# A change to a kernel

A Trainium2 kernel in raw Bass. Each change is traced through the code before it is run; then its result is given, and at the end why.

## The inputs

The reference program's inputs, by name, type and shape:

~~~text
x: float32 [16, 128, 128]
cond_1024: float32 [16, 128]
fside_BxSx3_0: float32 [16, 128, 3]
L0_cond_norm1_w: float32 [128]
L0_cond_qkv_w: float32 [384, 128]
L0_cond_q_norm_w: float32 [8]
L0_cond_k_norm_w: float32 [8]
L0_cond_proj_w: float32 [128, 128]
L0_cond_proj_b: float32 [128]
L0_cond_norm2_w: float32 [128]
L0_cond_w1: float32 [341, 128]
L0_cond_w3: float32 [341, 128]
L0_cond_w2: float32 [128, 341]
L0_cond_ada_w: float32 [768, 128]
L0_cond_ada_b: float32 [768]
L1_cond_norm_g: float32 [128]
L1_cond_norm_b: float32 [128]
L1_cond_Wq: float32 [128, 128]
L1_cond_bq: float32 [128]
L1_cond_Wk: float32 [128, 128]
L1_cond_bk: float32 [128]
L1_cond_Wv: float32 [128, 128]
L1_cond_bv: float32 [128]
L1_cond_emb_W: float32 [128, 256]
L1_cond_emb_b: float32 [256]
L1_cond_sn_g: float32 [128]
L1_cond_sn_b: float32 [128]
L1_cond_out_W: float32 [128, 128]
L1_cond_out_b: float32 [128]
~~~

## The kernel

This version passes the check below. Parts that the changes do not touch are left out, as marked.

~~~python
import math
import numpy as np
import concourse.bass as bass
from concourse import mybir
from concourse.alu_op_type import AluOpType as ALU
from contextlib import ExitStack
F32 = mybir.dt.float32
BF16 = mybir.dt.bfloat16
I32 = mybir.dt.int32
ACT = mybir.ActivationFunctionType
X_AXIS = mybir.AxisListType.X
B, T, D = 16, 128, 128
H = 16
DH = D // H
ROPE = DH // 6 * 6
AXES = ROPE // 2
FFN = int(2 * (4 * D) / 3)
FC = -(-FFN // 128)
LAST = FFN - (FC - 1) * 128
UNIT = 2
U = B // UNIT
PARTS3 = 3
ROWS3 = 32 * PARTS3
PADDED = 16
ROUNDS = 2
NC = 4
VSTEP = 32
VSIDE = 272
VCOLS = 544
NKB, NVP, NXS, NQK = 4, 8, 4, 4
EPS0, EPS1 = 1e-6, 1e-5
SCALE = DH ** -0.5
MAGIC = 0x5F3759DF
ROUND = 1.5 * 2.0 ** 23
TWO_PI_A = 6.28125
TWO_PI_B = float(np.float32(round((2 * math.pi - TWO_PI_A) * 2 ** 21) / 2 ** 21))
TWO_PI_C = 2 * math.pi - TWO_PI_A - TWO_PI_B
PI_BELOW = 3.1415925
A1, S1, G1, GB1, A2, S2, G2, A3, S3, NMOD = range(10)
R_ADA, R_N1, R_PB, R_N2, R_NG, R_NB, R_BK, R_EB, R_SG, R_SB, NROW = 0, 6, 7, 8, 9, 10, 11, 12, 14, 15, 16
FIRST_ROWS = 7
HEAD_B, MID_B, EARLY = 4, 8, 2
FIFTH6, FIVE4, THREE2 = -5.0 / 3.0, 1.25, 1.5
FRONT_B = 6
TBL = 4 * DH
LAST_A, LAST_POOL = B + 2, B - 4
CD_STEPS = U + 9
def is_seq(b):
    return not isinstance(b, int) or 0 <= b < B
def wait(eng, sem, value):
    if not isinstance(value, int) or value > 0:
        eng.wait_ge(sem, value)
def at(t, k):
    return isinstance(t, int) and t == k
def is_unit(u):
    return not isinstance(u, int) or 0 <= u < U
def dit_then_linear_attention(nc, x, cond, pos, norm1_w, qkv_w, q_norm_w, k_norm_w, proj_w, proj_b,
                              norm2_w, w1, w3, w2, ada_w, ada_b, norm_g, norm_b, Wq, bq, Wk, bk, Wv,
                              bv, emb_W, emb_b, sn_g, sn_b, out_W, out_b, out):
    ctx = ExitStack()
    with ctx:
        def sb(name, shape, dt=F32):
            return ctx.enter_context(nc.sbuf_tensor(name, shape, dt))
        def sem(name):
            return ctx.enter_context(nc.semaphore(name))
        ident = sb("ident", [128, 128])
        ones = sb("ones", [1, 128])
        blocks = sb("blocks", [128, 128])
        windows = sb("windows", [128, 2, 8])
        pmask = sb("pmask", [128, 2])
        rowmask = sb("rowmask", [128, 1])
        xin = sb("xin", [128, B, D])
        cond_n = sb("cond_n", [B, D])
        params_a = sb("params_a", [FIRST_ROWS, D])
        params_b = sb("params_b", [NROW - FIRST_ROWS, D])
        bqv = sb("bqv", [1, 3 * D])
        posn = sb("posn", [128, B * AXES])
        qkw = sb("qkw", [128, 2, DH])
        qkw_row = sb("qkw_row", [1, 2 * DH])
        qkv_n = sb("qkv_n", [128, 3, D])
        proj_n = sb("proj_n", [128, D])
        w1_n = sb("w1_n", [128, FC, D])
        w3_n = sb("w3_n", [128, FC, D])
        w2_n = sb("w2_n", [128, FC * 128])
        ada_n = sb("ada_n", [128, 6, D])
        emb_n = sb("emb_n", [128, 2 * D])
        lin_n = sb("lin_n", [128, 3, D])
        outw_n = sb("outw_n", [128, D])
        adaT = sb("adaT", [128, 6 * D])
        qkvT = sb("qkvT", [128, 3 * D])
        projT = sb("projT", [128, D])
        w1T = sb("w1T", [128, FC * 128])
        w3T = sb("w3T", [128, FC * 128])
        w2T = sb("w2T", [128, FC, D])
        lin = sb("lin", [128, 3, D])
        outw = sb("outw", [128, D])
        nbb = sb("nbb", [128, 128])
        bias_qvo = sb("bias_qvo", [128, 3 * D])
        bias_high = sb("bias_high", [128, 3 * D], BF16)
        bias_mid = sb("bias_mid", [128, 3 * D], BF16)
        bias_rest = sb("bias_rest", [128, 3 * D])
        bias_parts = sb("bias_parts", [ROWS3, 3 * D], BF16)
        share = sb("share", [ROWS3, 128], BF16)
        centre = sb("centre", [128, 128])
        linc = sb("linc", [128, 3, D])
        minus_half = sb("minus_half", [128, MID_B])
        gate = sb("gate", [128, B, D])
        bias_k = sb("bias_k", [128, 1])
        par = sb("par", [128, NROW])
        condT = sb("condT", [128, B])
        csilu = sb("csilu", [128, B])
        ctanh = sb("ctanh", [128, B])
        modr = sb("modr", [128, 6, B])
        embr = sb("embr", [128, 2, B])
        mods = sb("mods", [128, B, NMOD])
        ang = sb("ang", [128, 3, B * AXES])
        sincos = sb("sincos", [128, 3, B, AXES])
        turns = sb("turns", [128, B * AXES])
        rope = sb("rope", [128, B, TBL])
        res = sb("res", [128, B, D])
        big = res
        ms = sb("ms", [128, B])
        rstd_x = sb("rstd_x", [128, B])
        def many(name, count, *shape):
            return [sb(f"{name}{p}", [128, *shape]) for p in range(count)]
        xs = many("xs", NXS, D)
        hT = many("hT", 2, T)
        qk = many("qk", NQK, 2 * H, DH)
        sq = many("sq", 2, 2 * H, DH)
        nms = many("nms", 2, 2, 2 * H)
        ns = many("ns", 2, 2, 2 * H)
        ny = many("ny", 2, 2, 2 * H)
        nt = sb("nt", [128, 2, 2 * H])
        nw = sb("nw", [128, 2, 2 * H])
        nt_early = sb("nt_early", [128, 2, 2 * H])
        nw_early = sb("nw_early", [128, 2, 2 * H])
        three_halves = sb("three_halves", [128, 2, 2 * H])
        partner = many("partner", 2, 2 * H, ROPE)
        rot = many("rot", 2, 2 * H, DH)
        qkpad = many("qkpad", NKB, 2, H, PADDED)
        kBD = many("kBD", NKB, 2, 2, T)
        qTs = many("qTs", 2, 2, T)
        qTm = many("qTm", 2, 2, T)
        probs = many("probs", NC, 2, 2, T)
        vpad = many("vpad", NVP, VCOLS)
        oT4 = sb("oT4", [128, 2 * T])
        rsum = sb("rsum", [128, H])
        o = sb("o", [128, H, DH])
        oT = sb("oT", [128, T])
        pr = sb("pr", [128, T])
        x1 = sb("x1", [128, B, D])
        def two(name, *shape):
            return [sb(f"{name}{p}", [128, *shape]) for p in range(2)]
        rstd1 = sb("rstd1", [128, B])
        squares1 = sb("squares1", [128, B, 2])
        spread1 = sb("spread1", [128, B])
        ms1 = sb("ms1", [128, B])
        xs2 = two("xs2", UNIT, D)
        hT2 = two("hT2", UNIT, T)
        th = [sb(f"th{c}", [128, UNIT * T]) for c in range(FC)]
        yg = [sb(f"yg{c}", [128, UNIT * T]) for c in range(FC)]
        ff = [sb(f"ff{c}", [128, UNIT * T]) for c in range(FC)]
        fg = sb("fg", [128, UNIT, T])
        x2 = sb("x2", [128, B, D])
        bn = sb("bn", [128, B, 6])
        bn2 = sb("bn2", [128, B, 6])
        mv2 = sb("mv2", [128, B, 2])
        var2 = sb("var2", [128, B])
        rstd2 = sb("rstd2", [128, B])
        xs3 = two("xs3", UNIT, D)
        hT3 = two("hT3", UNIT, T)
        kmax = sb("kmax", [128, UNIT])
        knb = two("knb", UNIT)
# ... lines 174 to 181 left out
        qrec = two("qrec", UNIT, H)
        nmr3 = sb("nmr3", [128, B])
        qxT = two("qxT", UNIT, T)
        cx = two("cx", UNIT, D)
        y = sb("y", [128, B, D])
        bn3 = sb("bn3", [128, B, 6])
        mv3 = sb("mv3", [128, B, 2])
        var3 = sb("var3", [128, B])
        rstd3 = sb("rstd3", [128, B])
        xs4 = two("xs4", UNIT, D)
        hT4 = two("hT4", UNIT, T)
        th4 = two("th4", UNIT * T)
        hs = two("hs", UNIT * T)
        gated = two("gated", UNIT, D)
        bank = [ctx.enter_context(nc.psum_tensor(f"bank{i}", [128, 512], F32)) for i in range(8)]
        S_BANK, E_BANK, T_BANK, P_BANK, O_BANK, W_BANK = (0, 1), (2, 3), 4, 5, 6, 7
        GU_BANK, F_BANK, FT_BANK, X_BANK = (0, 1, 4), 2, 3, 7
        XC_BANK, QV_BANK, K_BANK, KT_BANK, CTX_BANK, QT_BANK, Y_BANK, XD_BANK, OUT_BANK = 7, 5, 6, 0, 1, 4, 2, 3, 0
# ... lines 200 to 284 left out
        c_xs = sem("c_xs")
        c_xsT = sem("c_xsT")
        c_hT = sem("c_hT")
        c_qv = sem("c_qv")
        c_k = sem("c_k")
# ... lines 290 to 302 left out
        c_ctx = sem("c_ctx")
        c_krec = sem("c_krec")
        c_cx = sem("c_cx")
        c_yp = sem("c_yp")
        c_y = sem("c_y")
        c_bn = sem("c_bn")
        c_mv = sem("c_mv")
        d_var = sem("d_var")
        d_rstd = sem("d_rstd")
        d_nmr = sem("d_nmr")
        d_xs = sem("d_xs")
        d_xsT = sem("d_xsT")
        d_hT = sem("d_hT")
        d_th = sem("d_th")
        d_hs = sem("d_hs")
        d_op = sem("d_op")
        d_gated = sem("d_gated")
        ld_gate = sem("ld_gate")
        NEWT, SEED, EARLY_NEWT = 10, 3, 7
        N_FIRST, N_SMALL, N_W, N_REST = 16 * 3, 16 * 8, 16 * 5, 16 * 8
        N_CONSTS = 10
        N_ROPE, N_ROPE_V = 8, 4
        P_COND, P_ADA1, P_MOD, P_QKV, P_ADA, P_MODS, P_PAR, P_W1, P_W3, P_W2, P_BIAS, P_LIN = range(1, 13)
        A_SQUARE, A_QKV, A_MID, A_SIN, A_ADA, A_W1, A_W3, A_TANH, A_DONE, A_SQUARES, A_OUTW = 1, 2, 3, 4, 5, 6, 7, 8, 10, 18, 19
        V_COND, V_ADA1, V_MS, V_MOD, V_QKW, V_ANG, V_MSMID, V_MODR, V_MODS, V_LIN, V_BIAS, V_DONE = (
            2, 3, 5, 8, 9, 18, 20, 22, 27, 31, 37, 38)
        block = ctx.enter_context(nc.Block())
        def heads(tile):
            return tile.rearrange("p (s h) d -> p s h d", s=2)
        def table(b, kind):
            return rope[:, b, 2 * DH * kind:2 * DH * (kind + 1)].rearrange("p (s d) -> p s d", s=2)
        def rope_part(eng, q, s, sm):
            own, other = s * DH, 2 * DH + s * DH
            for k in range(2):
                w_own = qkw[:, s:s + 1, k:ROPE:2].to_broadcast([128, B, AXES])
                w_other = qkw[:, s:s + 1, 1 - k:ROPE:2].to_broadcast([128, B, AXES])
                q.tensor_tensor(rope[:, :, own + k:own + ROPE:2], sincos[:, 1, :, :], w_own, ALU.mult).then_inc(sm, 1)
                signed = sincos[:, 0, :, :] if k else sincos[:, 2, :, :]
                q.tensor_tensor(rope[:, :, other + k:other + ROPE:2], signed, w_other, ALU.mult).then_inc(sm, 1)
        def score_bank(b, r, i):
            return bank[(E_BANK if b < EARLY and r == 1 else S_BANK)[i]]
        def scored(b, r, i):
            if b < EARLY:
                return ((s_s0, s_s1), (h_s0, h_s1))[r][i], b + 1
            return (s_s0, s_s1)[i], ROUNDS * b + r - 1
        def front_bank(b):
            return bank[O_BANK if b < FRONT_B and b % 2 else W_BANK]
        def pair(u):
            return slice(u * UNIT, (u + 1) * UNIT)
        def dyn_pair(u):
            return bass.ds(u * UNIT, UNIT)
        def flat(t_):
            return t_[:, :, :].rearrange("p u t -> p (u t)")
        def column(u, j, col):
            return mods[:, bass.ds(u * UNIT + j, 1), col:col + 1].rearrange("p a f -> p (a f)")
        def c_range():
            return range(CD_STEPS)
        def blocks_gpsimd(g):
            q = nc.gpsimd
            def wide(t_, u):
                return t_[:, pair(u)].unsqueeze(2).to_broadcast([128, UNIT, D])
            def split_biases():
                g.wait_ge(pv_v, V_BIAS)
                q.tensor_copy(bias_high[:, :], bias_qvo[:, :]).then_inc(c_bias, 1)
                g.wait_ge(c_bias, 1)
                q.tensor_tensor(bias_rest[:, :], bias_qvo[:, :], bias_high[:, :], ALU.subtract).then_inc(c_bias, 1)
                g.wait_ge(c_bias, 2)
                q.tensor_copy(bias_mid[:, :], bias_rest[:, :]).then_inc(c_bias, 1)
                q.tensor_copy(bias_parts[0:32, :], bias_high[0:32, :]).then_inc(c_bias, 1)
                g.wait_ge(c_bias, 4)
                q.tensor_copy(bias_parts[32:64, :], bias_mid[32:64, :]).then_inc(c_bias, 1)
                g.wait_ge(c_bias, 5)
                q.tensor_tensor(bias_parts[64:96, :], bias_rest[64:96, :], bias_mid[64:96, :], ALU.subtract).then_inc(c_bias, 1)
                g.wait_ge(c_bias, 6)
            def rms1(u):
                n, cols = 6 * u, pair(u)
                g.wait_ge(s_bn, UNIT * u + UNIT)
                q.tensor_tensor(squares1[:, cols, :], bn[:, cols, 1:6:3], bn[:, cols, 1:6:3], ALU.mult).then_inc(b_ms, 1)
                q.tensor_tensor(spread1[:, cols], bn[:, cols, 2], bn[:, cols, 5], ALU.add).then_inc(b_ms, 1)
                g.wait_ge(b_ms, n + 1)
                q.tensor_tensor(ms1[:, cols], squares1[:, cols, 0], squares1[:, cols, 1], ALU.add).then_inc(b_ms, 1)
                g.wait_ge(b_ms, n + 2)
                q.tensor_scalar(spread1[:, cols], spread1[:, cols], 1.0 / D, EPS0, ALU.mult, ALU.add).then_inc(b_ms, 1)
                g.wait_ge(b_ms, n + 3)
                q.tensor_scalar(ms1[:, cols], ms1[:, cols], 0.5, 0.0, ALU.mult, ALU.add).then_inc(b_ms, 1)
                g.wait_ge(b_ms, n + 5)
                q.tensor_tensor(ms1[:, cols], ms1[:, cols], spread1[:, cols], ALU.add).then_inc(b_ms, 1)
                g.wait_ge(b_ms, n + 6)
                q.tensor_tensor(rstd1[:, cols], ms1[:, cols], minus_half[:, 0:UNIT], ALU.pow).then_inc(b_rstd, 1)
            def std(u, ready, mv, var, added, rstd, made):
                g.wait_ge(ready, u + 1)
                q.tensor_scalar(var[:, pair(u)], mv[:, pair(u), 1], 1.0, EPS1, ALU.mult, ALU.add).then_inc(added, 1)
                g.wait_ge(added, u + 1)
                q.tensor_tensor(rstd[:, pair(u)], var[:, pair(u)], minus_half[:, 0:UNIT], ALU.pow).then_inc(made, 1)
            def std2(u):
                if is_unit(u):
                    std(u, b_mv, mv2, var2, c_var, rstd2, c_rstd)
            for u in range(U):
                if u == 2:
                    split_biases()
                rms1(u)
                g.wait_ge(b_rstd, u + 1)
                wait(g, b_xsT, u - 1)
                q.tensor_tensor(xs2[u % 2][:, :, :], x1[:, pair(u), :], wide(rstd1, u), ALU.mult).then_inc(b_xs, 1)
                std2(u - 4)
            std2(U - 4)
            std2(U - 3)
            for t in c_range():
                if t == 1:
                    std2(U - 2)
                if t == 2:
                    std2(U - 1)
                u = t - 3
                if is_unit(u):
                    g.wait_ge(c_qmax, u + 1)
                    wait(g, c_qe, u - 1)
                    q.tensor_tensor(qs[u % 2][:, :, :, :], qvb[u % 2][:, :, 0:D].rearrange("p u (h d) -> p u h d", d=DH),
                                    qmax[u % 2][:, :, :].unsqueeze(3).to_broadcast([128, UNIT, H, DH]), ALU.subtract).then_inc(c_qs, 1)
                u = t - 8
                if is_unit(u):
                    g.wait_ge(d_gated, u + 1)
                    q.tensor_tensor(res[:, pair(u), :], gated[u % 2][:, :, :], x2[:, pair(u), :], ALU.add).then_inc(s_res, 1)
                u = t - 5
                if is_unit(u):
                    g.wait_ge(c_mv, u + 1)
                    q.tensor_scalar(nmr3[:, pair(u)], mv3[:, pair(u), 0], -1.0, 0.0, ALU.mult, ALU.add)
                    std(u, c_mv, mv3, var3, d_var, rstd3, d_rstd)
                    g.wait_ge(d_rstd, u + 1)
                    q.tensor_tensor(nmr3[:, pair(u)], nmr3[:, pair(u)], rstd3[:, pair(u)], ALU.mult).then_inc(d_nmr, 1)
                u = t
                if is_unit(u):
                    g.wait_ge(c_rstd, u + 1)
                    wait(g, c_xsT, u - 1)
                    q.tensor_tensor(xs3[u % 2][:, :, :], x2[:, pair(u), :], wide(rstd2, u), ALU.mult).then_inc(c_xs, 1)
        def blocks_scalar(a, start=None):
            q = nc.scalar
            def modulated(dst, u, p, src, shift, scale):
                for j in range(UNIT):
                    last = q.activation(dst[p][:, j, :], src[:, j * T:(j + 1) * T], ACT.Identity,
                                        bias=column(u, j, shift), scale=column(u, j, scale))
                return last
            def tanh(t, c):
                u = t + 1
                if is_unit(u):
                    a.wait_ge(b_gu, FC * u + c + 1)
                    wait(a, b_y, FC * (u - 1) + c + 1)
                    q.activation(th[c][:, :], bank[GU_BANK[c]][:, 0:UNIT * T], ACT.Tanh, scale=0.5).then_inc(b_th, 1)
            def b_first(t):
                tanh(t, 0)
            def b_input(t, p):
                if is_unit(t + 2):
                    a.wait_ge(b_xsT, t + 3)
                    wait(a, b_gu, FC * (t + 1))
                    modulated(hT2, t + 2, p, bank[X_BANK], S2, A2).then_inc(b_hT, 1)
            def b_rest(t):
                tanh(t, 1)
                tanh(t, 2)
            def b_step(t, p):
                b_first(t)
                b_input(t, p)
                b_rest(t)
            if start is None:
                return b_first, b_input, b_rest
            for t in range(start, U):
                b_step(t, t % 2)
            a.wait_ge(pv_v, V_BIAS)
            for t in c_range():
                u = t - 2
                if is_unit(u):
                    a.wait_ge(c_nb, u + 1)
                    wait(a, c_kxTp, u - 1)
                    for j in range(UNIT):
                        last = q.activation(kx[u % 2][:, j, :], bank[K_BANK][:, j * T:(j + 1) * T], ACT.Exp,
                                            bias=knb[u % 2][:, j:j + 1])
                    last.then_inc(c_kx, 1)
                u = t - 1
                if is_unit(u):
                    a.wait_ge(c_qv, u + 1)
                    wait(a, c_qmax, u - 1)
                    wait(a, c_qs, u - 1)
                    wait(a, c_ctx, u - 1)
                    q.activation(qvb[u % 2][:, :, 0:2 * D], bank[QV_BANK][:, :].rearrange("p (u f) -> p u f", f=2 * D),
                                 ACT.Copy).then_inc(c_qvb, 1)
                u = t - 3
                if is_unit(u):
                    a.wait_ge(c_qxTp, u + 1)
                    wait(a, c_yp, u - 1)
                    q.activation(flat(qxT[u % 2]), bank[QT_BANK][:, 0:UNIT * T], ACT.Copy).then_inc(c_qxT, 1)
                u = t - 2
                if is_unit(u):
                    a.wait_ge(c_qs, u + 1)
                    wait(a, c_qsum, u - 1)
                    wait(a, c_qxTp, u - 1)
                    q.activation(qe[u % 2][:, :, :, :].rearrange("p u h d -> p (u h d)"),
                                 qs[u % 2][:, :, :, :].rearrange("p u h d -> p (u h d)"), ACT.Exp).then_inc(c_qe, 1)
                u = t - 5
                if is_unit(u):
                    a.wait_ge(d_xsT, u + 1)
                    wait(a, d_hs, u - 1)
                    modulated(hT4, u, u % 2, bank[XD_BANK], S3, A3).then_inc(d_hT, 1)
                    a.wait_ge(d_hT, u + 1)
                    q.activation(th4[u % 2][:, :], flat(hT4[u % 2]), ACT.Tanh, scale=0.5).then_inc(d_th, 1)
                u = t - 2
                if is_unit(u):
                    a.wait_ge(c_kxTp, u + 1)
                    wait(a, c_ctx, u - 1)
                    q.activation(flat(kxT[u % 2]), bank[KT_BANK][:, 0:UNIT * D], ACT.Copy).then_inc(c_kxT, 1)
                u = t - 4
                if is_unit(u):
                    a.wait_ge(d_nmr, u + 1)
                    wait(a, d_xsT, u - 1)
                    for j in range(UNIT):
                        last = q.activation(xs4[u % 2][:, j, :], y[:, UNIT * u + j, :], ACT.Identity,
                                            bias=nmr3[:, UNIT * u + j:UNIT * u + j + 1], scale=rstd3[:, UNIT * u + j:UNIT * u + j + 1])
                    last.then_inc(d_xs, 1)
        def blocks_vector(v, start=None):
            q = nc.vector
            def gate_(t, c):
                u = t + 1
                if is_unit(u):
                    v.wait_ge(b_th, FC * u + c + 1)
                    q.scalar_tensor_tensor(yg[c][:, :], th[c][:, :], 1.0, bank[GU_BANK[c]][:, 0:UNIT * T], ALU.add,
                                           ALU.mult).then_inc(b_y, 1)
            def gated_(t, c):
                u = t + 1
                if is_unit(u):
                    v.wait_ge(b_y, FC * u + c + 1)
                    wait(v, b_fm, u)
                    q.tensor_tensor(ff[c][:, :], bank[GU_BANK[c]][:, UNIT * T:], yg[c][:, :], ALU.mult).then_inc(b_ff, 1)
            def b_fed(t):
                if is_unit(t):
                    v.wait_ge(b_fm, t + 1)
                    wait(v, b_fgT, t)
                    q.tensor_tensor(fg[:, :, :], bank[F_BANK][:, 0:UNIT * T].rearrange("p (u t) -> p u t", t=T),
                                    mods[:, dyn_pair(t), G2:G2 + 1].to_broadcast([128, UNIT, T]), ALU.mult).then_inc(b_fg, 1)
            def b_first(t):
                gate_(t, 0)
            def b_rest(t):
                gated_(t, 0)
                gate_(t, 1)
                gated_(t, 1)
                gate_(t, 2)
                if is_unit(t):
                    v.wait_ge(b_fgT, t + 1)
                    q.tensor_tensor(x2[:, dyn_pair(t), :], bank[FT_BANK][:, 0:UNIT * D].rearrange("p (u f) -> p u f", f=D),
                                    x1[:, dyn_pair(t), :], ALU.add).then_inc(b_x2, 1)
                    v.wait_ge(b_x2, t + 1)
                gated_(t, 2)
                if is_unit(t):
                    for j in range(UNIT):
                        last = q.bn_stats(bn2[:, UNIT * t + j, :], x2[:, UNIT * t + j, :])
                    last.then_inc(b_bn, 1)
                    v.wait_ge(b_bn, t + 1)
                    for j in range(UNIT):
                        last = q.bn_aggr(mv2[:, UNIT * t + j, :], bn2[:, UNIT * t + j, :])
                    last.then_inc(b_mv, 1)
            def b_step(t):
                b_fed(t)
                b_first(t)
                b_rest(t)
            if start is None:
                return b_fed, b_first, b_rest
            def c_step(t):
                u = t - 3
                if is_unit(u):
                    v.wait_ge(c_qsum, u + 1)
                    wait(v, c_y, u - 1)
                    q.reciprocal(qrec[u % 2][:, :, :].rearrange("p u h -> p (u h)"),
                                 qsum[:, :, :].rearrange("p u h -> p (u h)")).then_inc(c_qrec, 1)
                u = t - 2
                if is_unit(u):
                    v.wait_ge(c_qvb, u + 1)
                    wait(v, c_qs, u - 1)
                    q.tensor_reduce(qmax[u % 2][:, :, :], qvb[u % 2][:, :, 0:D].rearrange("p u (h d) -> p u h d", d=DH),
                                    X_AXIS, ALU.max).then_inc(c_qmax, 1)
                u = t - 6
                if is_unit(u):
                    v.wait_ge(d_th, u + 1)
                    wait(v, d_op, u - 1)
                    q.scalar_tensor_tensor(hs[u % 2][:, :], th4[u % 2][:, :], 1.0, flat(hT4[u % 2]), ALU.add,
                                           ALU.mult).then_inc(d_hs, 1)
                u = t - 4
                if is_unit(u):
                    v.wait_ge(c_y, u + 1)
                    for j in range(UNIT):
                        last = q.bn_stats(bn3[:, UNIT * u + j, :], y[:, UNIT * u + j, :])
                    last.then_inc(c_bn, 1)
                u = t - 3
                ctx_ = bank[CTX_BANK][:, 0:UNIT * (D + 1)].rearrange("p (u f) -> p u f", f=D + 1)
                if is_unit(u):
                    v.wait_ge(c_ctx, u + 1)
                    q.reciprocal(krec[:, :], ctx_[:, :, D:D + 1].rearrange("p u a -> p (u a)")).then_inc(c_krec, 1)
                u = t - 4
                if is_unit(u):
                    v.wait_ge(c_bn, u + 1)
                    for j in range(UNIT):
                        last = q.bn_aggr(mv3[:, UNIT * u + j, :], bn3[:, UNIT * u + j, :])
                    last.then_inc(c_mv, 1)
                u = t - 3
                if is_unit(u):
                    v.wait_ge(c_krec, u + 1)
                    wait(v, c_yp, u - 1)
                    for j in range(UNIT):
                        last = q.scalar_tensor_tensor(cx[u % 2][:, j, :], ctx_[:, j, 0:D], krec[:, j:j + 1],
                                                      blocks[:, :], ALU.mult, ALU.mult)
                    last.then_inc(c_cx, 1)
                u = t - 6
                if is_unit(u):
                    v.wait_ge(d_op, u + 1)
                    wait(v, s_res, u - 1)
                    if u == 0:
                        v.wait_ge(ld_gate, 16)
                    q.tensor_tensor(gated[u % 2][:, :, :], bank[OUT_BANK][:, 0:UNIT * D].rearrange("p (u f) -> p u f", f=D),
                                    gate[:, pair(u), :], ALU.mult).then_inc(d_gated, 1)
                u = t
                if is_unit(u):
                    v.wait_ge(c_xsT, u + 1)
                    wait(v, c_k, u - 1)
                    q.tensor_copy(flat(hT3[u % 2]), bank[XC_BANK][:, 0:UNIT * T]).then_inc(c_hT, 1)
                u = t - 1
                if is_unit(u):
                    v.wait_ge(c_k, u + 1)
                    q.tensor_reduce(kmax[:, :], bank[K_BANK][:, 0:UNIT * T].rearrange("p (u t) -> p u t", t=T),
                                    X_AXIS, ALU.max, negate=True).then_inc(c_km, 1)
                u = t - 2
                if is_unit(u):
                    v.wait_ge(c_qe, u + 1)
                    q.tensor_reduce(qsum[:, :, :], qe[u % 2][:, :, :, :], X_AXIS, ALU.add).then_inc(c_qsum, 1)
                u = t - 1
                if is_unit(u):
                    v.wait_ge(c_km, u + 1)
                    wait(v, c_kx, u - 1)
                    q.tensor_scalar(knb[u % 2][:, :], kmax[:, :], bias_k[:, 0:1], bias_k[:, 0:1], ALU.subtract,
                                    ALU.add).then_inc(c_nb, 1)
                u = t - 3
                if is_unit(u):
                    v.wait_ge(c_yp, u + 1)
                    v.wait_ge(c_qrec, u + 1)
                    q.tensor_tensor(y[:, pair(u), :].rearrange("p u (h d) -> p (u h) d", d=DH),
                                    bank[Y_BANK][:, 0:UNIT * D].rearrange("p (g d) -> p g d", d=DH),
                                    qrec[u % 2][:, :, :].rearrange("p u h -> p (u h)").unsqueeze(2).to_broadcast([128, UNIT * H, DH]),
                                    ALU.mult).then_inc(c_y, 1)
            for t in range(start, U):
                if t >= U - 1:
                    c_step(t - (U - 1))
                b_step(t)
            for t in c_range():
                if t >= 1:
                    c_step(t)
        def blocks_tensor(e, start=None):
            q = nc.tensor
            def turned(dst, src, sm):
                for j in range(UNIT):
                    last = q.transpose(dst[:, j * 128:(j + 1) * 128], src(j), ident[:, :])
                last.then_inc(sm, 1)
            def hidden(t, p, c):
                u = t + 1
                if is_unit(u):
                    if c == 0:
                        e.wait_ge(b_hT, u + 1)
                        if at(u, 0):
                            e.wait_ge(s_max, NC * B)
                            e.wait_ge(s_kq, B)
                            e.wait_ge(pv_v, V_DONE)
                    wait(e, b_ff, FC * (u - 1) + c + 1)
                    q.matmul(bank[GU_BANK[c]][:, 0:UNIT * T], w1T[:, c * 128:c * 128 + 128], flat(hT2[1 - p]), start=True, stop=True)
                    q.matmul(bank[GU_BANK[c]][:, UNIT * T:], w3T[:, c * 128:c * 128 + 128], flat(hT2[1 - p]), start=True,
                             stop=True).then_inc(b_gu, 1)
            def back(t, c):
                if is_unit(t):
                    e.wait_ge(b_ff, FC * t + c + 1)
                    if c == 0:
                        wait(e, b_fg, t)
                        if at(t, 0):
                            e.wait_ge(s_p, NC * B)
                    last = q.matmul(bank[F_BANK][:, 0:UNIT * T], w2T[:, c, :], ff[c][:, :], start=c == 0, stop=c == FC - 1)
                    if c == FC - 1:
                        last.then_inc(b_fm, 1)
            def b_first(t, p):
                back(t, 0)
                hidden(t, p, 0)
            def b_input(t, p):
                if is_unit(t + 2):
                    e.wait_ge(b_xs, t + 3)
                    wait(e, b_hT, t + 2)
                    if at(t, -2):
                        e.wait_ge(s_v, B)
                        e.wait_ge(pv_v, V_BIAS)
                    turned(bank[X_BANK], lambda j: xs2[p][:, j, :], b_xsT)
            def b_rest(t, p):
                back(t, 1)
                back(t, 2)
                hidden(t, p, 1)
                hidden(t, p, 2)
                if is_unit(t):
                    e.wait_ge(b_fg, t + 1)
                    wait(e, b_x2, t)
                    turned(bank[FT_BANK], lambda j: fg[:, j, :], b_fgT)
            def b_step(t, p):
                b_first(t, p)
                b_input(t, p)
                b_rest(t, p)
            if start is None:
                return b_first, b_input, b_rest
            def c_step(t):
                u = t - 3
                if is_unit(u):
                    e.wait_ge(c_kxT, u + 1)
                    if u == 0:
                        e.wait_ge(b_ff, FC * U)
                    wait(e, c_cx, u)
                    for j in range(UNIT):
                        last = q.matmul(bank[CTX_BANK][:, j * (D + 1):(j + 1) * (D + 1)], kxT[u % 2][:, j, :],
                                        qvb[u % 2][:, j, D:2 * D + 1], start=True, stop=True)
                    last.then_inc(c_ctx, 1)
                u = t - 5
                if is_unit(u):
                    e.wait_ge(d_xs, u + 1)
                    if u == 0:
                        e.wait_ge(b_x2, U)
                    wait(e, d_hT, u)
                    turned(bank[XD_BANK], lambda j: xs4[u % 2][:, j, :], d_xsT)
                u = t - 3
                if is_unit(u):
                    e.wait_ge(c_qe, u + 1)
                    wait(e, c_qxT, u)
                    turned(bank[QT_BANK], lambda j: qe[u % 2][:, j, :, :].rearrange("p h d -> p (h d)"), c_qxTp)
                u = t - 6
                if is_unit(u):
                    e.wait_ge(d_hs, u + 1)
                    if u == 0:
                        e.wait_ge(pv_a, A_OUTW)
                    e.wait_ge(c_kxT, min(u + 4, U))
                    for j in range(UNIT):
                        dst = bank[OUT_BANK][:, j * D:(j + 1) * D]
                        q.matmul(dst, hs[u % 2][:, j * T:(j + 1) * T], outw[:, :], start=True, stop=False)
                        last = q.matmul(dst, share[:, :], bias_parts[:, 2 * D:], start=False, stop=True)
                    last.then_inc(d_op, 1)
                u = t
                if is_unit(u):
                    e.wait_ge(c_xs, u + 1)
                    if u == 0:
                        e.wait_ge(b_hT, U)
                    wait(e, c_hT, u)
                    turned(bank[XC_BANK], lambda j: xs3[u % 2][:, j, :], c_xsT)
                u = t - 1
                if is_unit(u):
                    e.wait_ge(c_hT, u + 1)
                    if u == 0:
                        e.wait_ge(s_on, B)
                        e.wait_ge(pv_v, V_DONE)
                    wait(e, c_kx, u)
                    q.matmul(bank[K_BANK][:, 0:UNIT * T], linc[:, 2, :], flat(hT3[u % 2]), start=True, stop=True).then_inc(c_k, 1)
                u = t - 3
                if is_unit(u):
# ... lines 758 to 774 left out
                if is_unit(u):
                    e.wait_ge(c_hT, u + 1)
                    wait(e, c_qvb, u)
                    if u == 0:
                        e.wait_ge(s_x1, B)
                        e.wait_ge(c_bias, 6)
                    for j in range(UNIT):
                        dst = bank[QV_BANK][:, j * 2 * D:(j + 1) * 2 * D]
                        q.matmul(dst, hT3[u % 2][:, j, :], linc[:, 0:2, :].rearrange("p c f -> p (c f)"), start=True, stop=False)
                        last = q.matmul(dst, share[:, :], bias_parts[:, 0:2 * D], start=False, stop=True)
                    last.then_inc(c_qv, 1)
# ... lines 786 to 793 left out
        def _(sp):
# ... lines 795 to 822 left out
            for u in range(U):
                sp.wait_ge(s_res, u + 1)
                sp.dma_start(out[pair(u), :, :].rearrange("b t f -> t b f"), res[:, pair(u), :]).then_inc(stored, 16)
            sp.wait_ge(stored, 16 * U)
        @block.gpsimd
        def _(g):
# ... lines 829 to 858 left out
            def values_seeded(first):
                for k in range(first, first + NVP // 2):
                    q.memset(vpad[k][:, :], 0.0).then_inc(seeded_g, 1)
                    g.wait_ge(seeded_g, 2 * k + 1)
                    sides = vpad[k][:, :].rearrange("p (a c) -> p a c", a=2)[:, :, 0:8 * VSTEP].rearrange("p a (i c) -> p a i c", c=VSTEP)
                    q.memset(sides[:, :, :, DH:DH + 1], 1.0).then_inc(seeded_g, 1)
            values_seeded(0)
            def input_rstd(rows, ready):
                g.wait_ge(pv_v, ready)
                q.tensor_tensor(rstd_x[:, rows], ms[:, rows], minus_half[:, 0:rows.stop - rows.start], ALU.pow).then_inc(p_rstd, 1)
# ... lines 869 to 907 left out
            def rsqrt_of_heads(b):
# ... lines 909 to 917 left out
                g.wait_ge(s_newton, done + 2)
                q.tensor_tensor(t_, three_halves[:, :, :], t_, ALU.subtract).then_inc(s_newton, 1)
                g.wait_ge(s_newton, done + 3)
                q.tensor_tensor(y_, y_, t_, ALU.mult).then_inc(s_newton, 1)
# ... lines 922 to 933 left out
            def added(b):
                if not is_seq(b):
                    return
                g.wait_ge(s_r1, b + 1)
                q.tensor_tensor(rot[b % 2][:, :, 0:ROPE], rot[b % 2][:, :, 0:ROPE], partner[b % 2][:, :, :],
                                ALU.add).then_inc(s_ad, 1)
# ... lines 940 to 983 left out
        def _(a):
            q = nc.scalar
            def input_rows(rows, sm):
                a.dma_start(xin[:, rows, :], x[rows, :, :].rearrange("b t f -> t b f")).then_inc(sm, 16)
# ... lines 988 to 994 left out
            a.wait_ge(pt, P_QKV)
            q.activation(qkvT[:, :], bank[3][:, 0:3 * D], ACT.Copy).then_inc(pv_a, 1)
            def first_modulations():
                a.wait_ge(pt, P_ADA)
                q.activation(adaT[:, 2 * D:6 * D], bank[2][:, :], ACT.Copy).then_inc(pv_a, 1)
            def angles():
                a.wait_ge(pv_v, V_ANG)
                q.activation(sincos[:, :, :, :].rearrange("p s b c -> p (s b c)"),
                             ang[:, :, :].rearrange("p s n -> p (s n)"), ACT.Sin).then_inc(pv_a, 1)
            def input_squares(rows, sm):
                a.wait_ge(sm, 16)
                q.activation(big[:, rows, :], xin[:, rows, :], ACT.Square).then_inc(pv_a, 1)
            def silu_input():
                a.wait_ge(pv_v, V_COND)
                q.activation(ctanh[:, :], condT[:, :], ACT.Tanh, scale=0.5).then_inc(pv_a, 1)
            def weights(made, src, dst, scale):
                a.wait_ge(pt, made)
                q.activation(dst, src, ACT.Copy, scale=scale).then_inc(pv_a, 1)
            def mod(b, col):
                return mods[:, b, col:col + 1]
            def exp(t, r, i):
                if not is_seq(t):
                    return
                a.wait_ge((s_e0, s_e1)[i], ROUNDS * t + r + 1)
                wait(a, s_o, ROUNDS * (t - 1) + r + 1)
                q.activation(probs[2 * r + i][:, :, :, :].rearrange("p f a t -> p (f a t)"), bank[E_BANK[i]][:, :],
                             ACT.Exp, scale=SCALE).then_inc(s_p, 1)
            def projected(b):
                if not is_seq(b):
                    return
                a.wait_ge(s_proj, b + 1)
                wait(a, s_prT, b)
                q.activation(pr[:, :], bank[P_BANK][:, 384:512], ACT.Identity, bias=mod(b, GB1), scale=mod(b, G1)).then_inc(s_pr, 1)
            def modulated_input(b):
                if not is_seq(b):
                    return
                a.wait_ge(s_xsT, b + 1)
                wait(a, s_qkv, b - 1)
                q.activation(hT[b % 2][:, :], front_bank(b)[:, 0:T], ACT.Identity, bias=mod(b, S1), scale=mod(b, A1)).then_inc(s_hT, 1)
            def queries_and_max(b):
                if not is_seq(b):
                    return
                a.wait_ge(s_tp, b + 1)
                wait(a, s_e0, ROUNDS * (b - 1))
                wait(a, s_e1, ROUNDS * (b - 1))
                q.activation(qTm[b % 2][:, :, :].rearrange("p f t -> p (f t)"), bank[P_BANK][:, 0:2 * T], ACT.Copy).then_inc(s_qTm, 1)
            def squares(b):
                if not is_seq(b):
                    return
                a.wait_ge(s_qkv, b + 1)
                wait(a, s_ss, b - 1)
                q.activation(sq[b % 2][:, :, :].rearrange("p h d -> p (h d)"), front_bank(b)[:, 128:128 + 2 * D], ACT.Square).then_inc(s_sq, 1)
            def queries_keys(b):
                if not is_seq(b):
                    return
                wait(a, s_pa, b - NQK + 1)
                wait(a, s_r1, b - NQK + 1)
                q.activation(qk[b % NQK][:, :, :].rearrange("p h d -> p (h d)"), front_bank(b)[:, 128:128 + 2 * D], ACT.Copy).then_inc(s_qk, 1)
            def values(b):
                if not is_seq(b):
                    return
                wait(a, s_o, ROUNDS * (b - NVP + 1))
                if b < NVP:
                    a.wait_ge(seeded_g, 2 * b + 2)
                spread = vpad[b % NVP][:, :].rearrange("p (a c) -> p a c", a=2)[:, :, 0:8 * VSTEP].rearrange(
                    "p a (i c) -> p i a c", c=VSTEP)[:, :, :, 0:DH]
                q.activation(spread, front_bank(b)[:, 384:512].rearrange("p (i a d) -> p i a d", i=8, a=2), ACT.Copy).then_inc(s_v, 1)
            def attended(b):
                if not is_seq(b):
                    return
                a.wait_ge(s_oTp, b + 1)
                wait(a, s_proj, b)
                q.activation(oT[:, :], bank[P_BANK][:, 256:384], ACT.Copy).then_inc(s_oT, 1)
            def summed(b):
                if not is_seq(b):
                    return
                a.wait_ge(s_o, ROUNDS * (b + 1))
                wait(a, s_oq, b)
                q.activation(oT4[:, :], bank[O_BANK][:, 0:2 * T], ACT.Copy).then_inc(s_oT4, 1)
            def front(b):
                modulated_input(b)
                squares(b)
                queries_keys(b)
                values(b)
            def square_sums_of_rows():
                a.wait_ge(ld_x, 16)
                for b in range(MID_B, B):
                    q.activation(big[:, b, :], xin[:, b, :], ACT.Square, scale=D ** -0.5, accum_out=ms[:, b:b + 1]).then_inc(pv_a, 1)
            def input_normed(b):
                a.wait_ge(p_rstd, 2)
                a.wait_ge(s_xs, b)
                a.wait_ge(s_xsT, b - NXS + 1)
                q.activation(xs[b % NXS][:, :], xin[:, b, :], ACT.Identity, scale=rstd_x[:, b:b + 1]).then_inc(s_xs, 1)
# ... lines 1088 to 1136 left out
            for t in range(LAST_A):
# ... lines 1138 to 1159 left out
                if t == B - 6:
                    a.wait_ge(ld_rest, N_REST)
                    q.activation(outw[:, :], outw_n[:, :], ACT.Copy, scale=0.5).then_inc(pv_a, 1)
            blocks_scalar(a, 2)
        @block.vector
# ... lines 1165 to 1167 left out
            def count(ins):
                nonlocal n
                n += 1
                ins.then_inc(pv_v, 1)
            def did(ins):
                count(ins)
                v.wait_ge(pv_v, n)
            def keys_seeded():
                for tile in qkpad:
                    q.memset(tile[:, :, :, :], 0.0).then_inc(seeded, 1)
                for k, tile in enumerate(qkpad):
                    v.wait_ge(seeded, k + 1)
                    q.memset(tile[:, 1, :, DH:DH + 1], 1.0).then_inc(seeded, 1)
# ... lines 1181 to 1188 left out
            def mean_squares(rows, ready, done):
                v.wait_ge(pv_a, ready)
                did(q.tensor_reduce(ms[:, rows], big[:, rows, :], X_AXIS, ALU.add))
                did(q.tensor_scalar(ms[:, rows], ms[:, rows], 1.0 / D, EPS0, ALU.mult, ALU.add))
                assert n == done
            def input_normed(b):
                wait(v, s_xsT, b - NXS + 1)
                q.tensor_scalar(xs[b % NXS][:, :], xin[:, b, :], rstd_x[:, b:b + 1], None, ALU.mult).then_inc(s_xs, 1)
# ... lines 1197 to 1222 left out
            def other_modulations():
                v.wait_ge(pt, P_PAR)
                count(q.tensor_copy(par[:, FIRST_ROWS:], bank[1][:, 64:64 + NROW - FIRST_ROWS]))
                did(q.tensor_tensor(modr[:, 2:6, :], bank[1][:, 0:4 * B].rearrange("p (c b) -> p c b", b=B),
                                    par[:, R_ADA + 2:R_ADA + 6].unsqueeze(2).to_broadcast([128, 4, B]), ALU.add))
                assert n == V_MODR
            def gates():
                count(q.tensor_copy(mods[:, :, G1], modr[:, 2, :]))
                count(q.tensor_scalar(mods[:, :, GB1], modr[:, 2, :], par[:, R_PB:R_PB + 1], None, ALU.mult))
                count(q.tensor_scalar(mods[:, :, A2], modr[:, 4, :], 1.0, par[:, R_N2:R_N2 + 1], ALU.add, ALU.mult))
                count(q.tensor_copy(mods[:, :, S2], modr[:, 3, :]))
                count(q.tensor_copy(mods[:, :, G2], modr[:, 5, :]))
                assert n == V_MODS
# ... lines 1236 to 1253 left out
            def centred():
                v.wait_ge(pt, P_LIN)
                count(q.tensor_copy(linc[:, :, :].rearrange("p c f -> p (c f)"), bank[T_BANK][:, 0:3 * D]))
                assert n == V_DONE
            def masks():
                v.wait_ge(consts, N_CONSTS)
                q.tensor_reduce(pmask[:, :], windows[:, 0, :].rearrange("p (j a) -> p a j", a=2), X_AXIS, ALU.add).then_inc(masked, 1)
                q.tensor_reduce(rowmask[:, :], windows[:, 1:2, :], X_AXIS, ALU.add).then_inc(masked, 1)
                v.wait_ge(masked, 2)
# ... lines 1263 to 1270 left out
            def sums(b):
                return bank[O_BANK][:, 2 * T:4 * T].rearrange("p (h w) -> p h w", w=PADDED)
            def reciprocals(b):
                if not is_seq(b):
                    return
                v.wait_ge(s_oq, b + 1)
                q.reciprocal(rsum[:, :], sums(b)[:, :, DH]).then_inc(s_rec, 1)
            def attended(b):
                if not is_seq(b):
                    return
                v.wait_ge(s_rec, b + 1)
                wait(v, s_oTp, b)
                q.tensor_tensor(o[:, :, :], sums(b)[:, :, 0:DH], rsum[:, :].unsqueeze(2).to_broadcast([128, H, DH]),
                                ALU.mult).then_inc(s_on, 1)
# ... lines 1285 to 1293 left out
            def queries(b):
                if not is_seq(b):
                    return
                q.tensor_scalar(qTs[b % 2][:, :, :].rearrange("p f t -> p (f t)"), bank[T_BANK][:, 0:2 * T], rowmask[:, 0:1], None,
                                ALU.mult).then_inc(s_kq, 1)
            def after_attention(b):
                if not is_seq(b):
                    return
                v.wait_ge(s_prT, b + 1)
                q.tensor_tensor(x1[:, b, :], bank[P_BANK][:, 256:384], xin[:, b, :], ALU.add).then_inc(s_x1, 1)
            def spread_of(b):
                if not is_seq(b):
                    return
                v.wait_ge(s_x1, b + 1)
                q.bn_stats(bn[:, b, :], x1[:, b, :]).then_inc(s_bn, 1)
            def square_sums(b):
                if not is_seq(b):
                    return
                v.wait_ge(s_sq, b + 1)
                q.tensor_reduce(nms[b // 2 % 2][:, b % 2, :], sq[b % 2][:, :, :], X_AXIS, ALU.add).then_inc(s_ss, 1)
# ... lines 1314 to 1343 left out
            def early_normed(b):
                v.wait_ge(s_ad, b + 1)
                q.tensor_tensor(qkpad[b % NKB][:, :, :, :].rearrange("p s h d -> p (s h) d")[:, :, 0:DH], rot[b % 2][:, :, :],
                                ny[0][:, b, :].unsqueeze(2).to_broadcast([128, 2 * H, DH]), ALU.mult).then_inc(h_nm, 1)
# ... lines 1348 to 1407 left out
        def _(e):
# ... lines 1409 to 1428 left out
            def first_modulations():
                e.wait_ge(ld_ada, 16)
                for c in range(2, 6):
                    last = q.transpose(bank[2][:, (c - 2) * 128:(c - 1) * 128], ada_n[:, c, :], ident[:, :])
                last.then_inc(pt, 1)
# ... lines 1434 to 1442 left out
            def prepare_hidden(src):
                e.wait_ge(ld_w, N_W)
                for c in range(FC):
                    last = q.transpose(bank[P_BANK][:, c * 128:c * 128 + 128], src[:, c, :], ident[:, :])
                last.then_inc(pt, 1)
            def prepare_outputs():
                for c in range(FC):
                    q.transpose(bank[P_BANK][:, c * 128:c * 128 + 128], w2_n[:, c * 128:c * 128 + 128], ident[:, :])
                e.wait_ge(ld_proj, 32)
                q.transpose(bank[P_BANK][:, FC * 128:FC * 128 + 128], proj_n[:, :], ident[:, :]).then_inc(pt, 1)
# ... lines 1453 to 1468 left out
            def prepare_centred():
                e.wait_ge(s_kq, B)
                q.matmul(bank[T_BANK][:, 0:3 * D], centre[:, :], lin[:, :, :].rearrange("p c f -> p (c f)"), start=True,
                         stop=True).then_inc(pt, 1)
# ... lines 1473 to 1482 left out
            def round_(t, r):
# ... lines 1484 to 1492 left out
                for f in range(2):
# ... lines 1494 to 1501 left out
                    if is_seq(t):
                        for k in range(2):
                            for i in range(2):
                                row = 32 * (2 * r + i)
                                rows = slice(row, row + 32)
                                last = q.matmul(bank[E_BANK[i]][:, (2 * f + k) * T:(2 * f + k + 1) * T], kBD[t % NKB][rows, f, k, :],
                                                qTm[t % 2][rows, f, :], start=True, stop=True)
                                if f == 1 and k == 1:
                                    last.then_inc((s_e0, s_e1)[i], 1)
            def projection(b):
                if not is_seq(b):
                    return
                e.wait_ge(s_oT, b + 1)
                q.matmul(bank[P_BANK][:, 384:512], projT[:, :], oT[:, :], start=True, stop=True).then_inc(s_proj, 1)
            def token_major(b):
                if not is_seq(b):
                    return
                e.wait_ge(s_oT4, b + 1)
                for r in range(2):
                    last = q.transpose(bank[O_BANK][:, (2 + r) * T:(3 + r) * T], oT4[:, r * T:(r + 1) * T], ident[:, :])
                last.then_inc(s_oq, 1)
            def halves(dst, at_, b, s):
                for f in range(2):
                    last = q.transpose(dst[:, at_ + f * T:at_ + (f + 1) * T],
                                       qkpad[b % NKB][:, s, 8 * f:8 * f + 8, :].rearrange("p h d -> p (h d)"), ident[:, :])
                return last
# ... lines 1528 to 1537 left out
            def input_turned(b):
                if not is_seq(b):
                    return
                e.wait_ge(s_xs, b + 1)
                wait(e, s_v, b - 1 if b < FRONT_B else b)
                q.transpose(front_bank(b)[:, 0:T], xs[b % NXS][:, :], ident[:, :]).then_inc(s_xsT, 1)
            def projected_turned(b):
                if not is_seq(b):
                    return
                e.wait_ge(s_pr, b + 1)
                q.transpose(bank[P_BANK][:, 256:384], pr[:, :], ident[:, :]).then_inc(s_prT, 1)
            def queries_keys_values(b):
                if not is_seq(b):
                    return
                e.wait_ge(s_hT, b + 1)
                q.matmul(front_bank(b)[:, 128:512], hT[b % 2][:, :], qkvT[:, :], start=True, stop=True).then_inc(s_qkv, 1)
            def queries_and_max(b):
                if not is_seq(b):
                    return
                e.wait_ge(s_max, NC * (b + 1))
                wait(e, s_x1, b - 2)
                halves(bank[P_BANK], 0, b, 0).then_inc(s_tp, 1)
# ... lines 1560 to 1651 left out
_INS = ['x', 'cond_1024', 'fside_BxSx3_0', 'L0_cond_norm1_w', 'L0_cond_qkv_w', 'L0_cond_q_norm_w', 'L0_cond_k_norm_w',
# ... lines 1653 to 1656 left out
def kernel(**inputs):
# ... lines 1658 to 1663 left out
    for name in _INS:
        a = _np.ascontiguousarray(inputs[name])
        arrays[f"in_{name}_dram"] = a
        args.append(nc.dram_tensor(f"in_{name}_dram", a.shape, _mybir.dt.from_np(a.dtype), kind="ExternalInput").ap())
    args.append(nc.dram_tensor("out_0_dram", (B, T, D), _mybir.dt.float32, kind="ExternalOutput").ap())
# ... lines 1669 to 1672 left out
~~~

## The check

Each version is built for the chip and then run in the instruction-level simulator with its race detector on. The run must end, and the outputs must be finite and agree with the reference within bounds. A version can fail by a data race, a semaphore race, a deadlock, NaN or inf, wrong values, a read of memory that it has not written, or a refusal by the build. The simulator fills memory that was never written with NaN and refuses most reads of bytes that still belong to an earlier tile.

## Change 1, to the kernel above

~~~diff
--- before.py
+++ after.py
@@ -45,6 +45,7 @@
 TBL = 4 * DH
 LAST_A, LAST_POOL = B + 2, B - 4
 CD_STEPS = U + 9
+JOIN, DRAIN = 2, U - 3
 def is_seq(b):
     return not isinstance(b, int) or 0 <= b < B
 def wait(eng, sem, value):
@@ -425,10 +426,12 @@
                 u = t - 5
                 if is_unit(u):
                     g.wait_ge(c_mv, u + 1)
-                    q.tensor_scalar(nmr3[:, pair(u)], mv3[:, pair(u), 0], -1.0, 0.0, ALU.mult, ALU.add)
+                    if u < DRAIN:
+                        q.tensor_scalar(nmr3[:, pair(u)], mv3[:, pair(u), 0], -1.0, 0.0, ALU.mult, ALU.add)
                     std(u, c_mv, mv3, var3, d_var, rstd3, d_rstd)
-                    g.wait_ge(d_rstd, u + 1)
-                    q.tensor_tensor(nmr3[:, pair(u)], nmr3[:, pair(u)], rstd3[:, pair(u)], ALU.mult).then_inc(d_nmr, 1)
+                    if u < DRAIN:
+                        g.wait_ge(d_rstd, u + 1)
+                        q.tensor_tensor(nmr3[:, pair(u)], nmr3[:, pair(u)], rstd3[:, pair(u)], ALU.mult).then_inc(d_nmr, 1)
                 u = t
                 if is_unit(u):
                     g.wait_ge(c_rstd, u + 1)
@@ -467,6 +470,10 @@
                 b_step(t, t % 2)
             a.wait_ge(pv_v, V_BIAS)
             for t in c_range():
+                u = t
+                if u == 0:
+                    a.wait_ge(c_xsT, u + 1)
+                    q.activation(flat(hT3[u % 2]), bank[XC_BANK][:, 0:UNIT * T], ACT.Copy).then_inc(c_hT, 1)
                 u = t - 2
                 if is_unit(u):
                     a.wait_ge(c_nb, u + 1)
@@ -483,6 +490,10 @@
                     wait(a, c_ctx, u - 1)
                     q.activation(qvb[u % 2][:, :, 0:2 * D], bank[QV_BANK][:, :].rearrange("p (u f) -> p u f", f=2 * D),
                                  ACT.Copy).then_inc(c_qvb, 1)
+                u = t
+                if 0 < u < JOIN:
+                    a.wait_ge(c_xsT, u + 1)
+                    q.activation(flat(hT3[u % 2]), bank[XC_BANK][:, 0:UNIT * T], ACT.Copy).then_inc(c_hT, 1)
                 u = t - 3
                 if is_unit(u):
                     a.wait_ge(c_qxTp, u + 1)
@@ -508,7 +519,7 @@
                     wait(a, c_ctx, u - 1)
                     q.activation(flat(kxT[u % 2]), bank[KT_BANK][:, 0:UNIT * D], ACT.Copy).then_inc(c_kxT, 1)
                 u = t - 4
-                if is_unit(u):
+                if is_unit(u) and u < DRAIN:
                     a.wait_ge(d_nmr, u + 1)
                     wait(a, d_xsT, u - 1)
                     for j in range(UNIT):
@@ -606,6 +617,15 @@
                         last = q.scalar_tensor_tensor(cx[u % 2][:, j, :], ctx_[:, j, 0:D], krec[:, j:j + 1],
                                                       blocks[:, :], ALU.mult, ALU.mult)
                     last.then_inc(c_cx, 1)
+                u = t - 4
+                if is_unit(u) and u >= DRAIN:
+                    v.wait_ge(d_rstd, u + 1)
+                    wait(v, d_xsT, u - 1)
+                    for j in range(UNIT):
+                        b = UNIT * u + j
+                        last = q.tensor_scalar(xs4[u % 2][:, j, :], y[:, b, :], mv3[:, b, 0:1], rstd3[:, b:b + 1], ALU.subtract,
+                                               ALU.mult)
+                    last.then_inc(d_xs, 1)
                 u = t - 6
                 if is_unit(u):
                     v.wait_ge(d_op, u + 1)
@@ -615,7 +635,7 @@
                     q.tensor_tensor(gated[u % 2][:, :, :], bank[OUT_BANK][:, 0:UNIT * D].rearrange("p (u f) -> p u f", f=D),
                                     gate[:, pair(u), :], ALU.mult).then_inc(d_gated, 1)
                 u = t
-                if is_unit(u):
+                if is_unit(u) and u >= JOIN:
                     v.wait_ge(c_xsT, u + 1)
                     wait(v, c_k, u - 1)
                     q.tensor_copy(flat(hT3[u % 2]), bank[XC_BANK][:, 0:UNIT * T]).then_inc(c_hT, 1)
~~~

### Trace

1. Diff, hunk by hunk.
 - Constants: `JOIN, DRAIN = 2, U - 3`. With B = 16 and UNIT = 2, U = 8, so DRAIN = 5 and CD_STEPS = 17. The name `DRAIN` touches no engine.
 - Pool, u = t - 5: both nmr3 operations and the `d_nmr` increment run only for u = 0..4. `std` still runs for every u.
 - ACT, start of a step: u = 0 copies bank 7 into hT3[0], incrementing `c_hT`.
 - ACT, after the qvb copy: u = 1 copies bank 7 into hT3[1], incrementing `c_hT`.
 - ACT, u = t - 4: xs4 is written only for u = 0..4.
 - DVE, after cx: xs4 for u = 5, 6, 7 by a `tensor_scalar` from y, mv3 and rstd3, incrementing `d_xs`.
 - DVE: the hT3 copy is kept for u = 2..7 only.

2. hT3 on ACT, u = 0. The wait is `a.wait_ge(c_xsT, u + 1)`, so 1. PE transposes xs3[0] into bank 7 after `e.wait_ge(b_hT, U)`, which closes the earlier ACT reads of that bank. hT3[0] has no earlier reader. Copying PSUM to SBUF in fp32 is legal for ACT.
 Can ACT block here? Its last B work is tanh at t = 6 (u = 7). Then it waits on V_BIAS and on c_xsT, which depends on Pool xs3(0) and PE. The PE placement of c_step(0) is left out; the printed DVE code used to make the same wait before `b_step(7)`, and nothing ACT does later is needed for c_xsT to reach 1.

3. u = 1 on ACT at t = 1. First comes qvb(0), waiting for c_qv 1; PE makes QV(0) from hT3[0], already produced at ACT t = 0. The QV lines are partly left out. Then c_xsT 2: PE's transpose for u = 1 waits c_hT 1, which is met. PE's transpose for u = 2 waits c_hT 2, so bank 7 is not overwritten during the ACT read. No cycle appears.

4. Handover of `c_hT` from ACT to DVE: can the increments for u = 1 and u = 2 change places? DVE at u = 2 waits `c_xsT` 3. PE produces that only after `wait(e, c_hT, u)` with u = 2, which needs both ACT increments. The handover is ordered. The WAR on hT3[0] is covered by c_k 1, and by c_xsT 3, since PE matmuls complete in program order. This holds for the K matmul; the step index of the QV matmul is left out.

5. Pool and nmr3. ACT now reads nmr3 for u ≤ 4 only and waits d_nmr up to 5; Pool raises d_nmr exactly five times. No one waits for 6. For u ≥ 5, `std` still waits c_mv u + 1, raises d_var, and raises d_rstd to u + 1.

6. DVE xs4 operands. For u = 5, DVE is at t = 9. y rows 10 and 11 were written by DVE at t = 8, and `v.wait_ge(c_y, u + 1)` before bn_stats orders that. mv3 comes from bn_aggr in the same step. The Trainium skill warns that same-engine read-after-write needs a semaphore; c_mv 6 reaches Pool, Pool raises d_var then d_rstd 6, and DVE waits d_rstd 6. That chain closes mv3 and rstd3. Both scalars are fp32 [128, 1], and (y - mean) * rstd equals rstd * y - mean * rstd. The values agree.

7. Does DVE at t = 9 block for ever on d_rstd 6? Pool delivers it at its t = 10, after qs(7) and res(2).
 - qs(7) waits c_qmax 8: DVE qmax(7) is earlier in the same DVE step. It waits c_qe 6: ACT qe(5) at ACT t = 7.
 - res(2) waits d_gated 3: DVE gated(2) at t = 8.
 For u = 6, Pool t = 11 has res(3), needing d_gated 4 from DVE t = 9, after xs4(5) but before t = 10. For u = 7, res(4) needs gated(4) at DVE t = 10. No cycle is seen.

8. WAR on xs4. u = 5 writes xs4[1], last read by the XD transpose of u = 3; `wait(v, d_xsT, u - 1)` asks for 4, which is exactly that transpose. u = 6 asks for 5 and u = 7 asks for 6. These close the buffer.

9. Handover of `d_xs` from ACT to DVE. ACT raises it for u = 0..4 (values 1..5), DVE for u = 5..7. PE's XD(4) does `e.wait_ge(d_xs, u + 1)`, so 5, and reads xs4[0]. Question: can DVE's increment for u = 5 come before ACT's for u = 4? Unlike c_hT, DVE waits only d_xsT 4, which shows XD(3) done and therefore ACT's first four increments, not the fifth.
 All other waits DVE passes before xs4(5) have to be searched for one that implies ACT xs4(4), the last operation of ACT t = 8:
 - qrec(6): c_qsum 7, from ACT qe(6), earlier in ACT t = 8.
 - qmax(7): c_qvb 8, earlier in ACT t = 8.
 - hs(3): d_th 4, earlier in ACT t = 8.
 - bn_stats(5): c_y 6, a DVE result of t = 8.
 - krec(6): c_ctx 7. PE ctx(6) waits c_kxT 7, the ACT copy immediately before xs4(4). On PE, ctx(6) comes ahead of XD(4) in step 9, so it does not show XD(4) either.
 - cx(6): c_krec 7 and c_yp 5.
 - xs4(5): d_rstd 6. Pool t = 10 needs c_qmax 8, c_qe 6, d_gated 3 and c_mv 6; none depends on ACT xs4(4). Pool's nmr(4) at t = 9 precedes ACT xs4(4), so it points the wrong way.
 No path exists from ACT's fifth d_xs increment to DVE's first one. With d_xs at 4, either ACT's u = 4 or DVE's u = 5 increment can make it 5.

10. Consequence. PE's wait for 5 can be met by DVE, and XD(4) would then read xs4[0] while ACT may still be writing it. In a usual timing ACT xs4(4) is probably done first, since DVE still has bn_stats, bn_aggr, cx and the Pool round trip to go; so values may well come out right. The ordering is still missing. By contrast, the ACT `input_normed` carries `a.wait_ge(s_xs, b)` before adding to a semaphore that DVE's `input_normed` also raises; the new DVE block has no `d_xs` wait.

11. Later waits. XD(5) asks for 6, which needs all five ACT increments plus DVE's first. XD(6) and XD(7) follow DVE order. Only the wait for 5 is ambiguous.

12. Weighing. The hT3 handover is closed by the bank-7 wait on c_hT; the space, operands and values hold; no deadlock is visible. The unordered increments of d_xs by ACT (u = 4) and DVE (u = 5) remain, on every schedule as a missing order even where the times happen to be kind. The forecast is a semaphore race on d_xs; a data race on xs4[0] is the same fault seen from memory and ranks second.

Verdict before the run: it fails with a semaphore race (chance of passing: 12 in 100).

### Result

The version failed with a semaphore race.

~~~text
SemaphoreRace: DVE (I-2679) increments semaphore 213:d_xs from 5 to 6 and is not ordered after PE (I-4452)'s wait for it >= 5, which can be met by Activation (I-1663) (incremented it to 5) and also by this update: on hardware the wait may pass after either.
~~~

## Trying a fix

Steps 9 and 10 found this: PE's wait for `d_xs` >= 5 counts ACT's fifth increment, yet DVE's u = 5 update, here 5 to 6, could also meet it. DVE must observe 5 before adding; its new block is the handover point.

~~~diff
--- before.py
+++ after.py
@@ -621,4 +621,5 @@
                 if is_unit(u) and u >= DRAIN:
                     v.wait_ge(d_rstd, u + 1)
+                    wait(v, d_xs, u)
                     wait(v, d_xsT, u - 1)
                     for j in range(UNIT):
~~~

At u = 5, DVE waits for ACT's five increments, so its own comes after every increment that PE's wait counts. The waits for 6 and 7 count DVE's own earlier updates. Deadlock is the new risk: ACT `xs4(4)` needs `d_nmr` 5 and `d_xsT` 3, both from work before DVE's t = 9 block, and nothing from `xs4(5)`. The `c_hT` handover already has its order through `c_xsT` 3. A fault behind left-out lines remains possible. Chance of passing: 93 in 100.

The patched version passed the check.

The pass confirms that the handover is ordered and that the added wait brings no deadlock; the patched version was not run on a chip. The patch cures the fault and keeps all parts of the change. It gives up the overlap of DVE's xs4(5) with ACT's xs4(4). Only the wait at u = 5 supplies the missing order. A separate semaphore for DVE's units, with PE choosing by `DRAIN`, is another place to mend, not run.

## Why change 1 failed

The rule that decides: for a wait for at least a count, an increment that the wait did not count is safe when it is ordered after the wait, or after the increments that the wait counted. It is the message's "not ordered after" rule with that second way added. In the kernel before the change ACT alone raised `d_xs`, in queue order.

A chip is exposed too: engines run in parallel and order only through semaphores, as the Trainium skill's architecture overview states, so PE could transpose an unfinished xs4[0]. How often is not run.

The trace in hindsight. Step 9 decided it and holds: it searched DVE's waits at t = 9 and found none that implies ACT's `d_xs` increment for u = 4. A recount agrees: `c_qvb` 8, `d_th` 4 and `c_kxT` 7 all come from ACT t = 8 ahead of xs4(4), and PE's ctx(6) precedes XD(4). Step 11's count for XD(5) holds because DVE's next xs4 follows hs(4), which waits `d_th` 5 from ACT t = 9. The data race on xs4[0], ranked second, is the same gap; the patched version passed without it. The cycle checks in steps 2 and 3 rest partly on left-out PE lines; the patched version keeps the ACT copies of hT3, so that doubt is settled for the simulator.

To carry over. When a change hands the increments of one counting semaphore from one engine to another mid-loop, check that the new engine's first increment is ordered after the old engine's last one, or else after every wait that counts that last one. A buffer-reuse wait such as `d_xsT` at u - 1 can fall one increment short.
